# Reordered shared-PSUM step table, with matching per-engine reorder of LN2, quantization, output copy and Wo steps in a software-pipelined adaLN block

A Trainium2 kernel in raw Bass, reviewed for correctness before it was run.

## The reference

~~~python
import numpy as np
import jax
import jax.numpy as jnp
def _softmax(x, axis=-1):
    return jax.nn.softmax(x, axis=axis)
def _gelu(x):
    return jax.nn.gelu(x, approximate=True)
def _silu(x):
    return jax.nn.silu(x)
def _sigmoid(x):
    return jax.nn.sigmoid(x)
def _layernorm(x, axis=-1, eps=1e-05):
    m = jnp.mean(x, axis=axis, keepdims=True)
    v = jnp.var(x, axis=axis, keepdims=True)
    return (x - m) / jnp.sqrt(v + eps)
def _scatter_add(tgt, idx, src, axis=0):
    return tgt.at[idx].add(src)
def _segment_sum(src, seg, n):
    return jax.ops.segment_sum(src, seg, n)
kernel_name = 'mk_adaln_d1_jaxref_r8_62244c'
def setup_inputs(seed: int=0):
    np.random.seed(seed)
    _w = jnp.asarray
    def _L0_attn_setup():
        import jax, jax.numpy as jnp
        import numpy as np
        HEADS = 16
        DIM_HEAD = 64
        EPS = 1e-08
        key = jax.random.key(seed)
        ks = jax.random.split(key, 5)
        B, N, D = (2, 256, 128)
        inner = HEADS * DIM_HEAD
        return {'x': jax.random.normal(ks[0], (B, N, D), jnp.float32), 'Wq': jax.random.normal(ks[1], (D, inner), jnp.float32) * D ** (-0.5), 'Wkv': jax.random.normal(ks[2], (D, 2 * inner), jnp.float32) * D ** (-0.5), 'Wo': jax.random.normal(ks[3], (inner, D), jnp.float32) * inner ** (-0.5), 'bo': jax.random.normal(ks[4], (D,), jnp.float32) * 0.02}
    _L0_attn_in = _L0_attn_setup()
    def _L0_ffn_setup():
        import jax, jax.numpy as jnp
        import numpy as np
        BLOCK = 16
        _GRID = jnp.array([0.0, 0.5, 1.0, 1.5, 2.0, 3.0, 4.0, 6.0], dtype=jnp.float32)
        _MID = jnp.array([0.25, 0.75, 1.25, 1.75, 2.5, 3.5, 5.0], dtype=jnp.float32)
        def fp4_quant_dequant(x):
            shape = x.shape
            xb = x.reshape(shape[:-1] + (shape[-1] // BLOCK, BLOCK))
            scale = jnp.max(jnp.abs(xb), axis=-1, keepdims=True) / 6.0
            scale = jnp.maximum(scale, jnp.float32(1e-12))
            xn = xb / scale
            idx = jnp.searchsorted(_MID, jnp.abs(xn))
            q = _GRID[idx] * jnp.sign(xn) * scale
            return q.reshape(shape)
        def fp4_linear(x, w):
            xq = fp4_quant_dequant(x)
            wq = fp4_quant_dequant(w)
            return jnp.einsum('bsk,nk->bsn', xq, wq)
        key = jax.random.key(seed)
        k1, k2, k3, k4 = jax.random.split(key, 4)
        H, I = (128, 352)
        x = jax.random.normal(k1, (4, 512, H), dtype=jnp.float32)
        w_gate = jax.random.normal(k2, (I, H), dtype=jnp.float32) * 0.02
        w_up = jax.random.normal(k3, (I, H), dtype=jnp.float32) * 0.02
        w_down = jax.random.normal(k4, (H, I), dtype=jnp.float32) * 0.02
        return {'x': x, 'w_gate': w_gate, 'w_up': w_up, 'w_down': w_down}
    _L0_ffn_in = _L0_ffn_setup()
    _L0_c = _w((lambda *s: np.random.randn(*s).astype(np.float32) * 0.05)(32, 128))
    _L0_wmod = _w((lambda *s: np.random.randn(*s).astype(np.float32) * 0.05)(128, 6 * 128) * 128 ** (-0.5))
    _d = {'L0_attn_x': _L0_attn_in['x'], 'L0_attn_Wq': _L0_attn_in['Wq'], 'L0_attn_Wkv': _L0_attn_in['Wkv'], 'L0_attn_Wo': _L0_attn_in['Wo'], 'L0_attn_bo': _L0_attn_in['bo'], 'L0_ffn_w_gate': _L0_ffn_in['w_gate'], 'L0_ffn_w_up': _L0_ffn_in['w_up'], 'L0_ffn_w_down': _L0_ffn_in['w_down'], 'L0_c': _L0_c, 'L0_wmod': _L0_wmod}
    _x0 = _d['L0_attn_x']
    _d['L0_attn_x'] = jax.random.normal(jax.random.fold_in(jax.random.key(seed), 1), (32, 256, 128), dtype=_x0.dtype)
    del _x0
    return _d
def reference(L0_attn_x, L0_attn_Wq, L0_attn_Wkv, L0_attn_Wo, L0_attn_bo, L0_ffn_w_gate, L0_ffn_w_up, L0_ffn_w_down, L0_c, L0_wmod):
    def _L0_attn_ref(x, Wq, Wkv, Wo, bo):
        import jax, jax.numpy as jnp
        import numpy as np
        HEADS = 16
        DIM_HEAD = 64
        EPS = 1e-08
        B, N, D = x.shape
        H, Dh = (HEADS, DIM_HEAD)
        scale = Dh ** (-0.5)
        q = (x @ Wq).reshape(B, N, H, Dh).transpose(0, 2, 1, 3)
        kv = x @ Wkv
        k = kv[..., :H * Dh].reshape(B, N, H, Dh).transpose(0, 2, 1, 3)
        v = kv[..., H * Dh:].reshape(B, N, H, Dh).transpose(0, 2, 1, 3)
        s = jnp.einsum('bhid,bhjd->bhij', q * scale, k)
        gm = jax.lax.stop_gradient(jnp.max(s, axis=-1, keepdims=True))
        causal_mask = jnp.triu(jnp.ones((N, N), bool), 1)
        p = jnp.where(causal_mask, 0.0, jnp.exp(s - gm))
        num = jnp.einsum('bhij,bhjd->bhid', p, v)
        out = num / (jnp.sum(p, axis=-1, keepdims=True) + EPS)
        out = out.transpose(0, 2, 1, 3).reshape(B, N, H * Dh)
        return out @ Wo + bo
    def _L0_ffn_ref(x, w_gate, w_up, w_down):
        import jax, jax.numpy as jnp
        import numpy as np
        BLOCK = 16
        _GRID = jnp.array([0.0, 0.5, 1.0, 1.5, 2.0, 3.0, 4.0, 6.0], dtype=jnp.float32)
        _MID = jnp.array([0.25, 0.75, 1.25, 1.75, 2.5, 3.5, 5.0], dtype=jnp.float32)
        def fp4_quant_dequant(x):
            shape = x.shape
            xb = x.reshape(shape[:-1] + (shape[-1] // BLOCK, BLOCK))
            scale = jnp.max(jnp.abs(xb), axis=-1, keepdims=True) / 6.0
            scale = jnp.maximum(scale, jnp.float32(1e-12))
            xn = xb / scale
            idx = jnp.searchsorted(_MID, jnp.abs(xn))
            q = _GRID[idx] * jnp.sign(xn) * scale
            return q.reshape(shape)
        def fp4_linear(x, w):
            xq = fp4_quant_dequant(x)
            wq = fp4_quant_dequant(w)
            return jnp.einsum('bsk,nk->bsn', xq, wq)
        gate = fp4_linear(x, w_gate)
        y = fp4_linear(x, w_up)
        h = jax.nn.silu(gate) * y
        return fp4_linear(h, w_down)
    x = L0_attn_x
    mod = (_silu(L0_c) @ L0_wmod).reshape(L0_c.shape[0], 6, 1, -1)
    sa, ca, ga, sb, cb, gb = (mod[:, 0], mod[:, 1], mod[:, 2], mod[:, 3], mod[:, 4], mod[:, 5])
    ga = (2 * (ga >= 0) - 1) * jnp.maximum(jnp.abs(ga), 0.25)
    gb = (2 * (gb >= 0) - 1) * jnp.maximum(jnp.abs(gb), 0.25)
    h = _layernorm(x, axis=-1) * (1 + ca) + sa
    x = x + ga * _L0_attn_ref(h, L0_attn_Wq, L0_attn_Wkv, L0_attn_Wo, L0_attn_bo)
    h = _layernorm(x, axis=-1) * (1 + cb) + sb
    x = x + gb * _L0_ffn_ref(h, L0_ffn_w_gate, L0_ffn_w_up, L0_ffn_w_down)
    return x
_drawn_inputs = setup_inputs
def setup_inputs(seed=0):
    import zlib
    import numpy as np
    out = dict(_drawn_inputs(seed))
    spreads = {}
    factors = {'L0_attn_bo': 8.0, 'L0_ffn_w_gate': 8.0, 'L0_ffn_w_up': 8.0, 'L0_ffn_w_down': 8.0}
    for name, (base, spread) in spreads.items():
        noise = np.random.default_rng([zlib.crc32(name.encode()), seed]).standard_normal(out[name].shape)
        drawn = base * np.exp(spread * noise) if base else spread * noise
        out[name] = jnp.asarray(drawn.astype(out[name].dtype))
    for name, factor in factors.items():
        out[name] = (out[name] * factor).astype(out[name].dtype)
    return out
~~~

## The kernel before

This version passed the check below.

Parts that the change does not touch are left out, as marked.

~~~python
from contextlib import ExitStack
import concourse.bass as bass
from concourse import mybir
ALU = mybir.AluOpType
ACT = mybir.ActivationFunctionType
AX = mybir.AxisListType
F32 = mybir.dt.float32
BF16 = mybir.dt.bfloat16
F32R = mybir.dt.float32r
I32 = mybir.dt.int32
P = 128
BLOCK = 16
EXPONENT = 0x7F800000
ROUND = 1.5 * 2.0 ** 22
TIE_DOWN = 1.0 - 2.0 ** -23
MASKED = -1.0e38
SOFTMAX_EPS = 1e-8
LN_EPS = 1e-5
UNITS = 8
PAIRS = UNITS // 2
class Steps:
    def __init__(self, eng, sem, per_batch=0, batch=0, done=0):
# ... lines 23 to 27 left out
def spread(scales, blocks):
    return scales.unsqueeze(2).to_broadcast([P, blocks, BLOCK])
def both_tiles(row):
    return row.unsqueeze(1).to_broadcast([P, 2, P])
def by_block(t, blocks):
    return t[:, 0:blocks * BLOCK].rearrange("p (b k) -> p b k", k=BLOCK)
def quantize_scales(nc, step, src, blocks, amax, scale, inverse):
    step(nc.vector.tensor_reduce(amax[:, 0:blocks], by_block(src, blocks), AX.X, ALU.max, apply_absolute_value=True))
    step(nc.vector.tensor_scalar(scale[:, 0:blocks], amax[:, 0:blocks], 1.0 / 6.0, 1e-12, ALU.mult, ALU.max))
    step(nc.vector.reciprocal(inverse[:, 0:blocks], scale[:, 0:blocks]))
def quantize_magic(nc, step, src, blocks, inverse, y, magic):
# ... lines 39 to 42 left out
    step(nc.vector.tensor_scalar(magic[:, 0:n], magic[:, 0:n], 1.0, ROUND, ALU.max, ALU.mult))
def quantize_round(eng, step, dst, blocks, scale, y, magic, parts=(0, 1, 2)):
    n = blocks * BLOCK
    if 0 in parts:
# ... lines 47 to 51 left out
SCALE_STEPS, MAGIC_STEPS, ROUND_STEPS = 3, 3, 3
QUANT_STEPS = SCALE_STEPS + MAGIC_STEPS
LN_STEPS = 4
X1_STEPS = LN_STEPS + 2
def adaln_block(nc, x, w_q, w_kv, w_o, b_o, w_gate, w_up, w_down, cond, w_mod, out):
    B, N, D = x.shape
    INNER = w_q.shape[1]
    I = w_gate.shape[0]
    DH = INNER // (2 * UNITS)
    SCALE = float(DH) ** -0.5
    TILES = N // P
    KCH = [min(P, I - k) for k in range(0, I, P)]
    IP = P * len(KCH)
    assert D == P and TILES == 2 and DH == 64 and I % BLOCK == 0 and INNER == 8 * P
    HALF = INNER // 2
    WB = 2 * len(KCH) * P + I
    x_v = x.rearrange("b (t p) c -> b p t c", p=P)
    out_v = out.rearrange("b (t p) c -> b p t c", p=P)
    with ExitStack() as ctx:
        def sb(name, shape, dt=F32):
            return ctx.enter_context(nc.sbuf_tensor(name, shape, dt))
        def sem(name):
            return ctx.enter_context(nc.semaphore(name))
# ... lines 75 to 148 left out
        ps_s = ctx.enter_context(nc.psum_tensor("ps_s", [P, 4, 512], F32))
        ps_o = ctx.enter_context(nc.psum_tensor("ps_o", [P, 512], F32))
        ps_m = [ctx.enter_context(nc.psum_tensor(f"ps_m{n}", [P, 512], F32)) for n in range(3)]
        mod_rows = nc.dram_tensor("mod_rows", [B, 5, P], F32, kind="Internal").ap()
# ... lines 153 to 216 left out
        hq_steps = [sem(f"hq_steps{k}") for k in range(2)]
        xq_round = sem("xq_round")
        hq_round = [sem(f"hq_round{k}") for k in range(2)]
        y_ready = sem("y_ready")
        class Has:
            def __init__(self, i):
                known = isinstance(i, int)
                self.attn = not known or 0 <= i < B
                self.next = not known or -1 <= i < B - 1
                self.next2 = not known or -1 <= i < B - 2
                self.prev = not known or 0 <= i - 1 < B
                self.prev2 = not known or 0 <= i - 2 < B
                self.i = i
            def unit(self, u):
                return self.attn if u >= 0 else self.prev
            def after(self, u):
                return not isinstance(self.i, int) or UNITS * self.i + u >= 0
        def i_is(i, n):
            return isinstance(i, int) and i == n
        def iterations(eng, body, last=B - 1):
            for i in range(-1, 3):
                body(i)
            with eng.Fori(3, last) as i:
                body(i)
            for i in range(last, B + 2):
                body(i)
        PLACES = {
            (0, 3): ("xqt", 2, 0), (0, 4): ("v", 0, 0), (0, 7): ("gate", 2, 0), (0, 8): ("up", 2, 0),
            (1, 3): ("wo", 1, 0), (1, 4): ("gate", 2, 1), (1, 7): ("v", 0, 1), (1, 8): ("up", 2, 1),
            (2, 3): ("wo", 1, 1), (2, 4): ("v", 0, 2), (2, 7): ("v", 0, 3), (2, 8): ("xt", -1, 0),
            (3, 3): ("hqt", 2, 0), (3, 4): ("hqt", 2, 1), (3, 7): ("down", 2, 0), (3, 8): ("down", 2, 1)}
        for j in range(PAIRS):
            for g, n in enumerate((0, 2, 5)):
                PLACES[j, n] = ("t", 0, 3 * (j - 1) + g) if j > 0 else ("t", 1, 3 * (PAIRS - 1) + g)
            for k, n in enumerate((1, 6)):
                PLACES[j, n] = ("qk", 0, 2 * (j + 1) + k) if j < PAIRS - 1 else ("qk", -1, k)
        assert len(PLACES) == 9 * PAIRS
        WEIGHT_PLACES = [(0, 7), (0, 8), (1, 4)]
        def shared_steps(i):
            steps = []
            for at in ([i - 1] if not isinstance(i, int) or i > -1 else []) + [i]:
                for n, place in enumerate(sorted(PLACES)):
                    kind, behind, part = PLACES[place]
                    if i_is(at, 1) and place in WEIGHT_PLACES:
                        steps.append((at is i, place, "weights", 0, WEIGHT_PLACES.index(place), n % 3))
                    elif not isinstance(at, int) or 0 <= at - behind < B:
                        steps.append((at is i, place, kind, at - behind, part, n % 3))
            found = {}
            for n, (now, place, kind, b, part, bank) in enumerate(steps):
                if now:
                    same = [x for x in steps[:n] if x[5] == bank]
                    found[place] = (kind, b, part, bank, same[-1][2:5] if same else None)
            return found
        PARTS = {"qk": UNITS, "v": 4, "hqt": 2, "wo": 2, "down": 2, "xqt": 1, "xt": 1, "gate": 2, "up": 2,
                 "weights": 3}
        READ = {"qk": (qk_ready, UNITS), "v": (v_ready, 4), "hqt": (hqt_ready, 2), "wo": (wo_scaled, 2),
                "down": (down_scaled, 2), "xqt": (xqt_ready, 2), "xt": (ht_ready, 2), "gate": (gated, 2),
                "up": (h_ready, 2), "weights": (weights_ready, 6)}
        def bank_read(kind, b, part):
            if kind == "t":
                return pt_ready[part % 3], PAIRS * b + part // 3 + 1
            ready, per_batch = READ[kind]
            return ready, per_batch * b + (part + 1) * per_batch // PARTS[kind]
        T_ON_ACT = (2,)
        SETUP_CACT = 2
        SETUP_CT = SETUP_CACT + 1
        SETUP_MODT = SETUP_CT + 2 + 2
        SETUP_ATTN = SETUP_MODT + 1
        SETUP_ROWS = SETUP_ATTN + 2 + 2 + 2 * 4 + 1
        SETUP_SCALES = SETUP_ROWS + 4 + SCALE_STEPS
        SETUP_MAGIC = SETUP_SCALES + MAGIC_STEPS
        POOL_SETUP = 7
        block = ctx.enter_context(nc.Block())
        @block.sync
        def _(sp):
# ... lines 292 to 297 left out
            sp.dma_start(bo_rows[:, :], b_o.partition_broadcast(B)).then_inc(bo_in, 16)
            sp.dma_start(wo[:, :, :], w_o.rearrange("(u p) c -> p u c", p=P)).then_inc(wo_in, 16)
            for n, w in enumerate((w_gate, w_up)):
                for k, rows_k in enumerate(KCH):
# ... lines 302 to 304 left out
            def body(i):
                has = Has(i)
                for j in range(PAIRS):
# ... lines 308 to 318 left out
                    if j == 3 and has.attn:
                        if has.prev:
                            sp.wait_ge(xgb_ready, i)
                            sp.wait_ge(h2_ready, i)
                        sp.dma_start(x_res[:, :, :], x_v[i]).then_inc(res_loaded, 16)
                        sp.dma_start(mod_a[:, :, :], mod_rows[i, 0:4].partition_broadcast(P)).then_inc(mod_a_loaded, 16)
                    if j == 3 and has.prev2:
                        sp.wait_ge(y_ready, 2 * (i - 1))
# ... lines 327 to 330 left out
        def _(pool):
# ... lines 332 to 336 left out
            init(nc.gpsimd.tensor_copy(ident_b[:, :], ident[:, :]))
            init(nc.gpsimd.affine_select(out=later_b[:, :], in_=later_b[:, :], compare_op=ALU.is_ge, fill=MASKED, base=0,
                                         pattern=[[-1, P]], channel_multiplier=1))
            init(nc.gpsimd.memset(expo[:, :], -0.5))
            init(nc.gpsimd.memset(ln_eps[:, :], LN_EPS))
            def normalize(b, u):
                pool.wait_ge(rden_ready, UNITS * b + u + 1)
                for h in range(2):
                    for t in range(2):
                        cols = probs[:, u % 4, h, t * P:(1 + 2 * t) * P]
                        s = 2 * h + t
                        if s == 0:
                            nc.gpsimd.tensor_tensor(cols, cols, r_den[:, u % 4, 0:1].to_broadcast([P, P]), ALU.mult)
                        else:
                            ins = nc.gpsimd.tensor_scalar(cols, cols, r_den[:, u % 4, s:s + 1], 1.0, ALU.mult, ALU.mult)
                    ins.then_inc(probs_ready, 1)
            def rstd(b, steps, stats_ready, counts, mv, var, r):
                pool.wait_ge(stats_ready, counts)
                nc.gpsimd.tensor_tensor(var[:, :], mv[:, :, 1], ln_eps[:, :], ALU.add).then_inc(steps, 1)
                pool.wait_ge(steps, 2 * b + 1)
                nc.gpsimd.tensor_tensor(r[:, :], var[:, :], expo[:, :], ALU.pow).then_inc(steps, 1)
            def body(i):
                has = Has(i)
                for j in range(PAIRS):
                    if has.unit(2 * j - 1):
                        normalize(i, 2 * j - 1)
                    if j == 0 and has.prev2:
                        pool.wait_ge(xq_steps, QUANT_STEPS * (i - 1))
                        if not isinstance(i, int) or i > 2:
                            pool.wait_ge(xqt_full, i - 2)
                        quantize_round(nc.gpsimd, Steps(pool, xq_round, ROUND_STEPS, i - 2), xq, 2 * P // BLOCK, scale[0],
                                       qy[0], qm[0])
                    if j == 1 and has.prev:
                        pool.wait_ge(res_loaded, 16 * i)
                        pool.wait_ge(mod_a_loaded, 16 * i)
                        if has.prev2:
                            pool.wait_ge(x1_steps, X1_STEPS * (i - 2) + 2)
                            pool.wait_ge(kept, i - 1)
                        nc.gpsimd.tensor_tensor(x_gb[:, :, :], x_res[:, :, :], both_tiles(mod_a[:, 1, :]),
                                                ALU.add).then_inc(xgb_ready, 1)
                    if j == 1 and has.next:
                        rstd(i + 1, ln1_pool, ln1_steps, LN_STEPS * (i + 2), mv1, var1, rstd1)
                    if j in (2, 3) and has.prev2:
                        round_hidden(i - 2, j - 2)
                    if j == 3 and has.prev:
                        pool.wait_ge(xn2_ready, 2 * i)
                        xn2_v, h2a_v, h2_v = (t[:, :].rearrange("p (t c) -> p t c", t=2) for t in (xn2, h2a, h2))
                        nc.gpsimd.tensor_tensor(h2a_v, xn2_v, both_tiles(mod_a[:, 2, :]), ALU.mult).then_inc(h2a_ready, 1)
                        pool.wait_ge(h2a_ready, i)
                        if has.prev2:
                            pool.wait_ge(xq_steps, QUANT_STEPS * (i - 1))
                        nc.gpsimd.tensor_tensor(h2_v, h2a_v, both_tiles(mod_a[:, 3, :]), ALU.add).then_inc(h2_ready, 1)
                    if i_is(i, 0) and j > 0:
                        pool.wait_ge(setup_dve, SETUP_MAGIC)
                        quantize_round(nc.gpsimd, Steps(pool, weights_round, done=j - 1), wfq, WB // BLOCK, scale_w,
                                       qy_w, qm_w, parts=(j - 1,))
                    if has.attn:
                        normalize(i, 2 * j)
                    if j == 0 and has.prev2:
                        if not isinstance(i, int) or i > 2:
                            pool.wait_ge(y_ready, 2 * (i - 2))
                        pool.wait_ge(wo_scaled, 2 * (i - 1))
                        nc.gpsimd.tensor_tensor(x1_keep[:, :, :], attn[:, :, :], x_gb[:, :, :], ALU.add).then_inc(kept, 1)
                    if j == 2 and has.prev:
                        rstd(i - 1, ln2_pool, x1_steps, X1_STEPS * i, mv2, var2, rstd2)
            def round_hidden(b, k):
                pool.wait_ge(hq_steps[k], QUANT_STEPS * (b + 1))
                if not isinstance(b, int) or b > 0:
                    pool.wait_ge(hqt_full, 2 * b)
                quantize_round(nc.gpsimd, Steps(pool, hq_round[k], ROUND_STEPS, b), hq[:, k, :], I // BLOCK, scale[k + 1],
                               qy[k + 1], qm[k + 1])
            iterations(pool, body)
        @block.scalar
        def _(act):
            act.wait_ge(cond_in, 32)
            nc.scalar.activation(c_act[:, :], c_in[:, :], ACT.Tanh, scale=0.5).then_inc(setup_act, 1)
            act.wait_ge(wq_in, 16)
            nc.scalar.activation(wq_r[0][:, :], wq[:, :], ACT.Copy, scale=SCALE).then_inc(attn_high, 1)
            act.wait_ge(wk_in, 16)
            nc.scalar.copy(wkv_r[0][:, 0:INNER], wkv[:, 0:INNER]).then_inc(attn_high, 1)
            act.wait_ge(wv_in, 16)
            nc.scalar.copy(wkv_r[0][:, INNER:2 * INNER], wkv[:, INNER:2 * INNER]).then_inc(attn_high, 1)
            act.wait_ge(setup_dve, SETUP_MODT)
            def body(i):
                has = Has(i)
                shared = shared_steps(i)
                for j in range(PAIRS):
                    def shared_reads(n):
                        kind, b, k, bank, _ = shared.get((j, n), (None, 0, 0, 0, None))
                        if kind == "t" and k % 3 in T_ON_ACT:
                            act.wait_ge(pt_full, 3 * PAIRS * b + k + 1)
                            nc.scalar.copy(probs_t[:, 4 * (k % 3):4 * (k % 3) + 4, :],
                                           ps_m[bank][:, :].rearrange("p (c j) -> p c j", c=4)).then_inc(pt_ready[k % 3], 1)
                        elif kind == "qk":
                            act.wait_ge(qk_full, UNITS * b + k + 1)
                            nc.scalar.copy(qk[:, k % 4, :, :], ps_m[bank][:, :].rearrange("p (n j) -> p n j", n=2)
                                           ).then_inc(qk_ready, 1)
                        elif kind == "v":
                            act.wait_ge(v_full, 4 * b + k + 1)
                            half, t = k // 2, k % 2
                            nc.scalar.copy(v[:, t, half * HALF:(half + 1) * HALF], ps_m[bank][:, :]).then_inc(v_ready, 1)
                        elif kind == "hqt":
                            act.wait_ge(hqt_full, 2 * b + k + 1)
                            nc.scalar.copy(hq_t[:, k, :], ps_m[bank][:, 0:IP]).then_inc(hqt_ready, 1)
                        elif kind == "xt":
                            act.wait_ge(xt_full, b + 1)
                            for h in (h_t, h_r[0]):
                                nc.scalar.activation(h[:, :], ps_m[bank][:, 0:N], ACT.Identity,
                                                     bias=mod_t[:, 0, bass.ds(b, 1)],
                                                     scale=mod_t[:, 1, bass.ds(b, 1)]).then_inc(ht_ready, 1)
                        elif kind == "gate":
                            act.wait_ge(gate_full, 2 * b + k + 1)
                            nc.scalar.activation(th[:, k, :], ps_m[bank][:, 0:I], ACT.Tanh, scale=0.5).then_inc(tanh_ready, 1)
                    def out_copy():
                        if j == 2 and has.prev:
                            act.wait_ge(wo_full, 2 * i)
                        at = 2 * ((j - 2) % PAIRS)
                        act.wait_ge(o_full, PAIRS * i + j - 1)
                        nc.scalar.copy(o_t[:, at:at + 2, :], ps_o[:, :].rearrange("p (u j) -> p u j", u=2)).then_inc(ot_ready, 1)
                    def exponentials(u, h):
                        act.wait_ge(masked, 16 * i + 2 * u + h + 1)
                        if h == 0 and has.after(u - 4):
                            act.wait_ge(pt_full, 3 * PAIRS * i + 3 * (u // 2 - 1))
                        for t in range(2):
                            s = 2 * h + t
                            ins = nc.scalar.activation(
                                probs[:, u % 4, h, t * P:(1 + 2 * t) * P],
                                ps_s[:, 2 * (u % 2) + h, t * N:t * N + (1 + t) * P], ACT.Exp,
                                bias=neg_max[:, u % 4, s:s + 1], accum_out=den[:, u % 4, s:s + 1])
                        ins.then_inc(exp_done, 1)
                    has_out = has.unit(2 * (j - 2))
                    if has.attn:
                        exponentials(2 * j, 0)
                        exponentials(2 * j, 1)
                    if has_out and j == 1:
                        out_copy()
                    for n in (0, 1, 2, 3):
                        shared_reads(n)
                    if has.attn:
                        exponentials(2 * j + 1, 0)
                    shared_reads(4)
                    shared_reads(5)
                    if has.attn:
                        exponentials(2 * j + 1, 1)
                    for n in (6, 7, 8):
                        shared_reads(n)
                    if has_out and j != 1:
                        out_copy()
            iterations(act, body)
        @block.vector
        def _(dve):
            def split(step, src, parts):
                step(nc.vector.tensor_copy(parts[0], src))
                step(nc.vector.tensor_tensor(parts[1], src, parts[0], ALU.subtract))
            step = Steps(dve, setup_dve)
            dve.wait_ge(setup_act, 1)
            step(nc.vector.scalar_tensor_tensor(c_act[:, :], c_act[:, :], 1.0, c_in[:, :], ALU.add, ALU.mult))
            step(nc.vector.tensor_scalar(c_act[:, :], c_act[:, :], 0.5, None, ALU.mult))
            assert step.count == SETUP_CACT
            dve.wait_ge(setup_pe, 1)
            step(nc.vector.tensor_copy(c_t[:, :], ps_m[0][:, 0:B]))
            assert step.count == SETUP_CT
            dve.wait_ge(wq_in, 16)
            dve.wait_ge(attn_high, 1)
            step(nc.vector.scalar_tensor_tensor(wq_r[1][:, :], wq[:, :], SCALE, wq_r[0][:, :], ALU.mult, ALU.subtract))
            def low_part(n):
                cols = slice(n * INNER, (n + 1) * INNER)
                dve.wait_ge(wv_in if n else wk_in, 16)
                dve.wait_ge(attn_high, 2 + n)
                step(nc.vector.tensor_tensor(wkv_r[1][:, cols], wkv[:, cols], wkv_r[0][:, cols], ALU.subtract))
            low_part(0)
            dve.wait_ge(setup_pe, 4)
            step(nc.vector.tensor_copy(mod_t[:, 0, :], ps_m[0][:, 0:B]))
            step(nc.vector.tensor_scalar(mod_t[:, 1, :], ps_m[0][:, B:2 * B], 1.0, None, ALU.add))
            assert step.count == SETUP_MODT
            low_part(1)
# ... lines 513 to 528 left out
            def weight_scales():
                for n in range(2):
                    at = (n * len(KCH) + len(KCH) - 1) * P
                    step(nc.vector.memset(wf[KCH[-1]:P, at:at + P], 0.0))
                    step(nc.vector.memset(hq[:, n, I:IP], 0.0))
                dve.wait_ge(ffn_w_in, 16 * (2 * len(KCH) + 1))
                quantize_scales(nc, step, wf, WB // BLOCK, amax_w, scale_w, inv_w)
                assert step.count == SETUP_SCALES
            def body(i):
                has = Has(i)
                shared = shared_steps(i)
                def shared_reads(j, n):
                    kind, b, k, bank, _ = shared.get((j, n), (None, 0, 0, 0, None))
                    if kind == "t" and k % 3 not in T_ON_ACT:
                        dve.wait_ge(pt_full, 3 * PAIRS * b + k + 1)
                        nc.vector.tensor_copy(probs_t[:, 4 * (k % 3):4 * (k % 3) + 4, :],
                                              ps_m[bank][:, :].rearrange("p (c j) -> p c j", c=4)).then_inc(pt_ready[k % 3], 1)
# ... lines 546 to 556 left out
                    elif kind == "xqt":
                        dve.wait_ge(xqt_full, b + 1)
                        split(Steps(dve, xqt_ready, 2, b), ps_m[bank][:, 0:N], [w[:, :] for w in xq_r])
                    elif kind == "gate":
                        dve.wait_ge(tanh_ready, 2 * b + k + 1)
                        nc.vector.scalar_tensor_tensor(sg[:, k, :], th[:, k, :], 1.0, ps_m[bank][:, 0:I], ALU.add,
                                                       ALU.mult).then_inc(gated, 1)
                    elif kind == "up":
                        dve.wait_ge(up_full, 2 * b + k + 1)
                        dve.wait_ge(gated, 2 * b + k + 1)
                        nc.vector.scalar_tensor_tensor(hh[:, k, :], sg[:, k, :], 0.5, ps_m[bank][:, 0:I], ALU.mult,
                                                       ALU.mult).then_inc(h_ready, 1)
                    elif kind == "wo":
                        dve.wait_ge(wo_full, 2 * b + k + 1)
                        dve.wait_ge(mod_a_loaded, 16 * (b + 1))
                        if has.prev2:
                            dve.wait_ge(kept, i - 1)
                        nc.vector.tensor_tensor(attn[:, k, :], ps_m[bank][:, 0:P], mod_a[:, 0, :], ALU.mult).then_inc(wo_scaled, 1)
                        dve.wait_ge(wo_scaled, 2 * b + k + 1)
                        dve.wait_ge(xgb_ready, b + 1)
                        nc.vector.tensor_tensor(x1[:, k, :], attn[:, k, :], x_gb[:, k, :], ALU.add).then_inc(x1_steps, 1)
                    elif kind == "down":
                        dve.wait_ge(down_full, 2 * b + k + 1)
                        dve.wait_ge(mod_b_loaded, 16 * (b + 1))
                        nc.vector.tensor_tensor(ffn[:, k, :], ps_m[bank][:, 0:P], mod_b[:, :], ALU.mult).then_inc(down_scaled, 1)
                        dve.wait_ge(down_scaled, 2 * b + k + 1)
                        dve.wait_ge(kept, b + 1)
                        if not isinstance(b, int) or b > 0:
                            dve.wait_ge(stored, 16 * b)
                        nc.vector.tensor_tensor(y_out[:, k, :], ffn[:, k, :], x1_keep[:, k, :], ALU.add).then_inc(y_ready, 1)
                def normalized(dst, src, mv, r, ready):
                    for t in range(2):
                        nc.vector.scalar_tensor_tensor(dst[t], src[:, t, :], mv[:, t, 0:1], r[:, t:t + 1].to_broadcast([P, P]),
                                                       ALU.subtract, ALU.mult).then_inc(ready, 1)
                def layer_norm_stats(src, stats, mv, steps, done):
                    for t in range(2):
                        nc.vector.bn_stats(stats[:, t, :], src[:, t, :]).then_inc(steps, 1)
                    dve.wait_ge(steps, done + 2)
                    nc.vector.memset(tick[:, :], 0.0).then_inc(ticks, 1)
                    for t in range(2):
                        nc.vector.bn_aggr(mv[:, t, :], stats[:, t, :]).then_inc(steps, 1)
                def hidden_scales(b, k):
                    dve.wait_ge(h_ready, 2 * b + k + 1)
                    if not isinstance(b, int) or b > 0:
                        dve.wait_ge(hq_round[k], ROUND_STEPS * b)
                    quantize_scales(nc, Steps(dve, hq_steps[k], QUANT_STEPS, b), hh[:, k, :], I // BLOCK, amax[k + 1],
                                    scale[k + 1], inverse[k + 1])
                def hidden_magic(b, k):
                    quantize_magic(nc, Steps(dve, hq_steps[k], QUANT_STEPS, b, SCALE_STEPS), hh[:, k, :], I // BLOCK,
                                   inverse[k + 1], qy[k + 1], qm[k + 1])
                def maxima(u):
                    dve.wait_ge(s_full, UNITS * i + u + 1)
# ... lines 609 to 611 left out
                def denominators(u):
                    dve.wait_ge(exp_done, 16 * i + 2 * u + 2)
                    nc.vector.tensor_scalar(den_eps[:, u % 4, :], den[:, u % 4, :], SOFTMAX_EPS, None,
                                            ALU.add).then_inc(eps_added, 1)
                    dve.wait_ge(eps_added, UNITS * i + u + 1)
                    nc.vector.reciprocal(r_den[:, u % 4, :], den_eps[:, u % 4, :]).then_inc(rden_ready, 1)
                for j in range(PAIRS):
                    if has.unit(2 * j - 1):
                        denominators(2 * j - 1)
                    if has.attn:
                        maxima(2 * j)
                    if j == 3 and has.next:
                        dve.wait_ge(ht_ready, 2 * (i + 2))
                        nc.vector.tensor_tensor(h_r[1][:, :], h_t[:, :], h_r[0][:, :], ALU.subtract).then_inc(hr_ready, 1)
                    if has.attn:
                        maxima(2 * j + 1)
                    shared_reads(j, 0)
                    shared_reads(j, 2)
                    if has.attn:
                        denominators(2 * j)
                    if j in (1, 2) and has.prev2:
                        hidden_scales(i - 2, j - 1)
                    if j == 3 and has.prev:
                        dve.wait_ge(ln2_pool, 2 * i)
                        normalized([xn2[:, t * P:t * P + P] for t in range(2)], x1, mv2, rstd2, xn2_ready)
                    shared_reads(j, 3)
                    if j == 0 and has.next:
                        dve.wait_ge(x_loaded, 16 * (i + 2))
                        layer_norm_stats(x_in, stats1, mv1, ln1_steps, LN_STEPS * (i + 1))
                    if j == 1 and has.next:
                        dve.wait_ge(ln1_pool, 2 * (i + 2))
                        normalized([xn[:, t, :] for t in range(2)], x_in, mv1, rstd1, xn_ready)
                    shared_reads(j, 4)
                    shared_reads(j, 5)
                    if j in (1, 2) and has.prev2:
                        hidden_magic(i - 2, j - 1)
                    if j == 2 and has.prev:
                        dve.wait_ge(x1_steps, X1_STEPS * (i - 1) + 2)
                        layer_norm_stats(x1, stats2, mv2, x1_steps, X1_STEPS * (i - 1) + 2)
                    shared_reads(j, 7)
                    shared_reads(j, 8)
                    if j == 3 and has.prev:
                        dve.wait_ge(h2_ready, i)
                        if has.prev2:
                            dve.wait_ge(xq_round, ROUND_STEPS * (i - 1))
                        quantize_scales(nc, Steps(dve, xq_steps, QUANT_STEPS, i - 1), h2, 2 * P // BLOCK, amax[0], scale[0],
                                        inverse[0])
                        quantize_magic(nc, Steps(dve, xq_steps, QUANT_STEPS, i - 1, SCALE_STEPS), h2, 2 * P // BLOCK,
                                       inverse[0], qy[0], qm[0])
                    if j == 3 and i_is(i, -1):
                        modulation_rows()
                        weight_scales()
                    if j == 0 and i_is(i, 0):
                        quantize_magic(nc, step, wf, WB // BLOCK, inv_w, qy_w, qm_w)
                        assert step.count == SETUP_MAGIC
            iterations(dve, body)
        @block.tensor
        def _(pe):
            def transpose(dst, src, n=P):
                return nc.tensor.transpose(dst, src, ident[0:n, 0:n])
            pe.wait_ge(pool_setup, POOL_SETUP)
            pe.wait_ge(setup_dve, SETUP_CACT)
            transpose(ps_m[0][:, 0:B], c_act[:, :], B).then_inc(setup_pe, 1)
            pe.wait_ge(setup_dve, SETUP_CT)
            for n in range(2):
# ... lines 677 to 684 left out
            def matmul_parts(dst, left, right):
                for n, (l, r) in enumerate(((0, 1), (1, 0), (0, 0))):
                    mm = nc.tensor.matmul(dst, left[l], right[r], start=(n == 0), stop=(n == 2))
                return mm
            def shared_step(kind, b, k, bank):
# ... lines 690 to 714 left out
                elif kind == "weights":
                    if k == 0:
                        pe.wait_ge(weights_round, ROUND_STEPS)
                    for c, rows_c in enumerate(KCH):
                        if k < 2:
# ... lines 720 to 725 left out
                elif kind == "wo":
                    if i_is(b, 0):
                        pe.wait_ge(wo_in, 16)
                    pe.wait_ge(ot_ready, PAIRS * (b + 1))
                    for u in range(UNITS):
                        mm = nc.tensor.matmul(ps_m[bank][:, 0:P], o_t[:, u, k * P:(k + 1) * P], wo[:, u, :],
                                              start=(u == 0), stop=(u == UNITS - 1))
                    mm.then_inc(wo_full, 1)
                elif kind == "xqt":
                    pe.wait_ge(xq_round, ROUND_STEPS * (b + 1))
                    for t in range(2):
                        mm = transpose(ps_m[bank][:, t * P:(t + 1) * P], xq[:, t * P:(t + 1) * P])
                    mm.then_inc(xqt_full, 1)
                elif kind in ("gate", "up"):
                    n = 0 if kind == "gate" else 1
# ... lines 741 to 744 left out
                    matmul_parts(ps_m[bank][:, 0:I], [x[:, k * P:(k + 1) * P] for x in xq_r],
                                 [w[:, n, 0:I] for w in wgu_r]).then_inc(up_full if n else gate_full, 1)
                elif kind == "hqt":
                    pe.wait_ge(hq_round[k], ROUND_STEPS * (b + 1))
                    for c in range(len(KCH)):
                        mm = transpose(ps_m[bank][:, c * P:(c + 1) * P], hq[:, k, c * P:(c + 1) * P])
# ... lines 751 to 757 left out
            def body(i):
# ... lines 759 to 784 left out
                def values(j):
                    pair = (j - 2) % PAIRS
                    for g in range(3):
                        pe.wait_ge(pt_ready[g], PAIRS * i + j - 1)
                    if j >= 2:
                        pe.wait_ge(v_ready, 4 * i + 2)
                    elif not isinstance(i, int) or i > 0:
                        pe.wait_ge(v_ready, 4 * i)
                    if has.after(2 * (j - 3)):
                        pe.wait_ge(ot_ready, PAIRS * i + j - 2)
                    for k in range(2):
                        for n, (keys, q0) in enumerate(((0, 0), (1, P))):
                            for h in range(2):
                                col = (2 * (2 * pair + k) + h) * DH
# ... lines 799 to 802 left out
                    mm.then_inc(o_full, 1)
                for j in range(PAIRS):
                    if has.attn:
                        scores(2 * j)
                        scores(2 * j + 1)
                    if has.unit(2 * (j - 2)):
                        values(j)
                    if has.attn:
                        mask(2 * j, 0)
                        mask(2 * j, 1)
                    at_place(j, 0)
                    at_place(j, 1)
                    if has.attn:
                        mask(2 * j + 1, 0)
                        mask(2 * j + 1, 1)
                    for n in range(2, 9):
                        at_place(j, n)
            iterations(pe, body)
_INS = ["L0_attn_x", "L0_attn_Wq", "L0_attn_Wkv", "L0_attn_Wo", "L0_attn_bo", "L0_ffn_w_gate", "L0_ffn_w_up",
        "L0_ffn_w_down", "L0_c", "L0_wmod"]
def kernel(**inputs):
    import numpy as np
    import concourse.bacc as bacc
    from concourse.bass_utils import run_bass_kernel_spmd
    nc = bacc.Bacc("TRN2", target_bir_lowering=False, num_devices=1)
    arrays, args = {}, []
    for name in _INS:
        a = np.ascontiguousarray(inputs[name])
        arrays[name] = a
        args.append(nc.dram_tensor(name, a.shape, mybir.dt.from_np(a.dtype), kind="ExternalInput").ap())
    out = nc.dram_tensor("out", arrays["L0_attn_x"].shape, F32, kind="ExternalOutput").ap()
    adaln_block(nc, *args, out)
    result = run_bass_kernel_spmd(nc, [arrays], core_ids=[0])
    return result.results[0]["out"]
~~~

## The change

The rewrite replaces the hand-numbered `PLACES` table with a per-pair `SHARED` list, so that pairs may hold different numbers of steps while three PSUM banks still rotate. Both `wo` steps move to the end of pair 1. That lets the FP4 rounding of `xq` finish inside the same iteration instead of spilling into the next. The vector, scalar and GpSimd streams are reordered to follow the new table, and the scalar engine's wait on `wo_full` is dropped because `wo` now precedes `values(2)`.

~~~diff
--- before.py
+++ after.py
@@ -239,20 +239,23 @@
             with eng.Fori(3, last) as i:
                 body(i)
             for i in range(last, B + 2):
                 body(i)
-        PLACES = {
-            (0, 3): ("xqt", 2, 0), (0, 4): ("v", 0, 0), (0, 7): ("gate", 2, 0), (0, 8): ("up", 2, 0),
-            (1, 3): ("wo", 1, 0), (1, 4): ("gate", 2, 1), (1, 7): ("v", 0, 1), (1, 8): ("up", 2, 1),
-            (2, 3): ("wo", 1, 1), (2, 4): ("v", 0, 2), (2, 7): ("v", 0, 3), (2, 8): ("xt", -1, 0),
-            (3, 3): ("hqt", 2, 0), (3, 4): ("hqt", 2, 1), (3, 7): ("down", 2, 0), (3, 8): ("down", 2, 1)}
-        for j in range(PAIRS):
-            for g, n in enumerate((0, 2, 5)):
-                PLACES[j, n] = ("t", 0, 3 * (j - 1) + g) if j > 0 else ("t", 1, 3 * (PAIRS - 1) + g)
-            for k, n in enumerate((1, 6)):
-                PLACES[j, n] = ("qk", 0, 2 * (j + 1) + k) if j < PAIRS - 1 else ("qk", -1, k)
-        assert len(PLACES) == 9 * PAIRS
-        WEIGHT_PLACES = [(0, 7), (0, 8), (1, 4)]
+        SHARED = (
+            ("t0", "qk0", "t1", ("v", 0, 0), ("xqt", 2, 0), "qk1", "t2", ("gate", 2, 0), ("v", 0, 1)),
+            ("t0", "qk0", "t1", ("up", 2, 0), ("gate", 2, 1), "t2", "qk1", ("up", 2, 1), ("wo", 1, 0), ("wo", 1, 1)),
+            ("t0", "qk0", "t1", ("v", 0, 2), ("hqt", 2, 0), "t2", "qk1", ("v", 0, 3), ("xt", -1, 0)),
+            ("t0", "qk0", "t1", ("hqt", 2, 1), "t2", "qk1", ("down", 2, 0), ("down", 2, 1)))
+        def place_of(j, step):
+            part = int(step[-1]) if isinstance(step, str) else 0
+            if not isinstance(step, str):
+                return step
+            if step[0] == "t":
+                return ("t", 0, 3 * (j - 1) + part) if j > 0 else ("t", 1, 3 * (PAIRS - 1) + part)
+            return ("qk", 0, 2 * (j + 1) + part) if j < PAIRS - 1 else ("qk", -1, part)
+        PLACES = {(j, n): place_of(j, step) for j in range(PAIRS) for n, step in enumerate(SHARED[j])}
+        assert len(PLACES) % 3 == 0
+        WEIGHT_PLACES = [(0, 7), (1, 3), (1, 4)]
         def shared_steps(i):
             steps = []
             for at in ([i - 1] if not isinstance(i, int) or i > -1 else []) + [i]:
                 for n, place in enumerate(sorted(PLACES)):
@@ -359,14 +362,8 @@
                 has = Has(i)
                 for j in range(PAIRS):
                     if has.unit(2 * j - 1):
                         normalize(i, 2 * j - 1)
-                    if j == 0 and has.prev2:
-                        pool.wait_ge(xq_steps, QUANT_STEPS * (i - 1))
-                        if not isinstance(i, int) or i > 2:
-                            pool.wait_ge(xqt_full, i - 2)
-                        quantize_round(nc.gpsimd, Steps(pool, xq_round, ROUND_STEPS, i - 2), xq, 2 * P // BLOCK, scale[0],
-                                       qy[0], qm[0])
                     if j == 1 and has.prev:
                         pool.wait_ge(res_loaded, 16 * i)
                         pool.wait_ge(mod_a_loaded, 16 * i)
                         if has.prev2:
@@ -375,31 +372,37 @@
                         nc.gpsimd.tensor_tensor(x_gb[:, :, :], x_res[:, :, :], both_tiles(mod_a[:, 1, :]),
                                                 ALU.add).then_inc(xgb_ready, 1)
                     if j == 1 and has.next:
                         rstd(i + 1, ln1_pool, ln1_steps, LN_STEPS * (i + 2), mv1, var1, rstd1)
-                    if j in (2, 3) and has.prev2:
-                        round_hidden(i - 2, j - 2)
-                    if j == 3 and has.prev:
+                    if j == 2 and has.prev:
+                        rstd(i - 1, ln2_pool, x1_steps, X1_STEPS * i, mv2, var2, rstd2)
+                    if j in (1, 3) and has.prev2:
+                        round_hidden(i - 2, (j - 1) // 2)
+                    if i_is(i, 0) and j > 0:
+                        pool.wait_ge(setup_dve, SETUP_MAGIC)
+                        quantize_round(nc.gpsimd, Steps(pool, weights_round, done=j - 1), wfq, WB // BLOCK, scale_w,
+                                       qy_w, qm_w, parts=(j - 1,))
+                    if has.attn:
+                        normalize(i, 2 * j)
+                    if j == 0 and has.prev2:
+                        if not isinstance(i, int) or i > 2:
+                            pool.wait_ge(y_ready, 2 * (i - 2))
+                        pool.wait_ge(wo_scaled, 2 * (i - 1))
+                        nc.gpsimd.tensor_tensor(x1_keep[:, :, :], attn[:, :, :], x_gb[:, :, :], ALU.add).then_inc(kept, 1)
+                    if j == 2 and has.prev:
                         pool.wait_ge(xn2_ready, 2 * i)
                         xn2_v, h2a_v, h2_v = (t[:, :].rearrange("p (t c) -> p t c", t=2) for t in (xn2, h2a, h2))
                         nc.gpsimd.tensor_tensor(h2a_v, xn2_v, both_tiles(mod_a[:, 2, :]), ALU.mult).then_inc(h2a_ready, 1)
                         pool.wait_ge(h2a_ready, i)
                         if has.prev2:
                             pool.wait_ge(xq_steps, QUANT_STEPS * (i - 1))
                         nc.gpsimd.tensor_tensor(h2_v, h2a_v, both_tiles(mod_a[:, 3, :]), ALU.add).then_inc(h2_ready, 1)
-                    if i_is(i, 0) and j > 0:
-                        pool.wait_ge(setup_dve, SETUP_MAGIC)
-                        quantize_round(nc.gpsimd, Steps(pool, weights_round, done=j - 1), wfq, WB // BLOCK, scale_w,
-                                       qy_w, qm_w, parts=(j - 1,))
-                    if has.attn:
-                        normalize(i, 2 * j)
-                    if j == 0 and has.prev2:
-                        if not isinstance(i, int) or i > 2:
-                            pool.wait_ge(y_ready, 2 * (i - 2))
-                        pool.wait_ge(wo_scaled, 2 * (i - 1))
-                        nc.gpsimd.tensor_tensor(x1_keep[:, :, :], attn[:, :, :], x_gb[:, :, :], ALU.add).then_inc(kept, 1)
-                    if j == 2 and has.prev:
-                        rstd(i - 1, ln2_pool, x1_steps, X1_STEPS * i, mv2, var2, rstd2)
+                    if j == 3 and has.prev:
+                        pool.wait_ge(xq_steps, QUANT_STEPS * i)
+                        if has.prev2:
+                            pool.wait_ge(xqt_full, i - 1)
+                        quantize_round(nc.gpsimd, Steps(pool, xq_round, ROUND_STEPS, i - 1), xq, 2 * P // BLOCK, scale[0],
+                                       qy[0], qm[0])
             def round_hidden(b, k):
                 pool.wait_ge(hq_steps[k], QUANT_STEPS * (b + 1))
                 if not isinstance(b, int) or b > 0:
                     pool.wait_ge(hqt_full, 2 * b)
@@ -447,10 +450,8 @@
                         elif kind == "gate":
                             act.wait_ge(gate_full, 2 * b + k + 1)
                             nc.scalar.activation(th[:, k, :], ps_m[bank][:, 0:I], ACT.Tanh, scale=0.5).then_inc(tanh_ready, 1)
                     def out_copy():
-                        if j == 2 and has.prev:
-                            act.wait_ge(wo_full, 2 * i)
                         at = 2 * ((j - 2) % PAIRS)
                         act.wait_ge(o_full, PAIRS * i + j - 1)
                         nc.scalar.copy(o_t[:, at:at + 2, :], ps_o[:, :].rearrange("p (u j) -> p u j", u=2)).then_inc(ot_ready, 1)
                     def exponentials(u, h):
@@ -463,26 +464,28 @@
                                 probs[:, u % 4, h, t * P:(1 + 2 * t) * P],
                                 ps_s[:, 2 * (u % 2) + h, t * N:t * N + (1 + t) * P], ACT.Exp,
                                 bias=neg_max[:, u % 4, s:s + 1], accum_out=den[:, u % 4, s:s + 1])
                         ins.then_inc(exp_done, 1)
-                    has_out = has.unit(2 * (j - 2))
                     if has.attn:
                         exponentials(2 * j, 0)
                         exponentials(2 * j, 1)
-                    if has_out and j == 1:
+                    first = 5 if j == 2 else 4
+                    for n in range(first):
+                        shared_reads(n)
+                    if has.attn:
+                        exponentials(2 * j + 1, 0)
+                    for n in range(first, 6):
+                        shared_reads(n)
+                    if j == 1 and has.prev:
                         out_copy()
-                    for n in (0, 1, 2, 3):
+                    if has.attn:
+                        exponentials(2 * j + 1, 1)
+                    for n in range(6, 8):
                         shared_reads(n)
-                    if has.attn:
-                        exponentials(2 * j + 1, 0)
-                    shared_reads(4)
-                    shared_reads(5)
-                    if has.attn:
-                        exponentials(2 * j + 1, 1)
-                    for n in (6, 7, 8):
+                    if j != 1 and has.unit(2 * (j - 2)):
+                        out_copy()
+                    for n in range(8, len(SHARED[j])):
                         shared_reads(n)
-                    if has_out and j != 1:
-                        out_copy()
             iterations(act, body)
         @block.vector
         def _(dve):
             def split(step, src, parts):
@@ -625,40 +628,43 @@
                         nc.vector.tensor_tensor(h_r[1][:, :], h_t[:, :], h_r[0][:, :], ALU.subtract).then_inc(hr_ready, 1)
                     if has.attn:
                         maxima(2 * j + 1)
                     shared_reads(j, 0)
+                    if j == 2 and has.prev:
+                        dve.wait_ge(x1_steps, X1_STEPS * (i - 1) + 2)
+                        layer_norm_stats(x1, stats2, mv2, x1_steps, X1_STEPS * (i - 1) + 2)
                     shared_reads(j, 2)
+                    shared_reads(j, 3)
                     if has.attn:
                         denominators(2 * j)
-                    if j in (1, 2) and has.prev2:
-                        hidden_scales(i - 2, j - 1)
-                    if j == 3 and has.prev:
-                        dve.wait_ge(ln2_pool, 2 * i)
-                        normalized([xn2[:, t * P:t * P + P] for t in range(2)], x1, mv2, rstd2, xn2_ready)
-                    shared_reads(j, 3)
+                    shared_reads(j, 4)
+                    if j == 1 and has.prev2:
+                        hidden_scales(i - 2, 0)
                     if j == 0 and has.next:
                         dve.wait_ge(x_loaded, 16 * (i + 2))
                         layer_norm_stats(x_in, stats1, mv1, ln1_steps, LN_STEPS * (i + 1))
+                    if j == 1 and has.prev2:
+                        hidden_magic(i - 2, 0)
+                    if j == 2 and has.prev2:
+                        hidden_scales(i - 2, 1)
+                    if j == 2 and has.prev:
+                        dve.wait_ge(ln2_pool, 2 * i)
+                        normalized([xn2[:, t * P:t * P + P] for t in range(2)], x1, mv2, rstd2, xn2_ready)
+                    if j == 2 and has.prev2:
+                        hidden_magic(i - 2, 1)
                     if j == 1 and has.next:
                         dve.wait_ge(ln1_pool, 2 * (i + 2))
                         normalized([xn[:, t, :] for t in range(2)], x_in, mv1, rstd1, xn_ready)
-                    shared_reads(j, 4)
-                    shared_reads(j, 5)
-                    if j in (1, 2) and has.prev2:
-                        hidden_magic(i - 2, j - 1)
-                    if j == 2 and has.prev:
-                        dve.wait_ge(x1_steps, X1_STEPS * (i - 1) + 2)
-                        layer_norm_stats(x1, stats2, mv2, x1_steps, X1_STEPS * (i - 1) + 2)
-                    shared_reads(j, 7)
-                    shared_reads(j, 8)
                     if j == 3 and has.prev:
                         dve.wait_ge(h2_ready, i)
                         if has.prev2:
                             dve.wait_ge(xq_round, ROUND_STEPS * (i - 1))
                         quantize_scales(nc, Steps(dve, xq_steps, QUANT_STEPS, i - 1), h2, 2 * P // BLOCK, amax[0], scale[0],
                                         inverse[0])
                         quantize_magic(nc, Steps(dve, xq_steps, QUANT_STEPS, i - 1, SCALE_STEPS), h2, 2 * P // BLOCK,
                                        inverse[0], qy[0], qm[0])
+                    for n in range(5, len(SHARED[j])):
+                        shared_reads(j, n)
                     if j == 3 and i_is(i, -1):
                         modulation_rows()
                         weight_scales()
                     if j == 0 and i_is(i, 0):
@@ -814,9 +820,9 @@
                     at_place(j, 1)
                     if has.attn:
                         mask(2 * j + 1, 0)
                         mask(2 * j + 1, 1)
-                    for n in range(2, 9):
+                    for n in range(2, len(SHARED[j])):
                         at_place(j, n)
             iterations(pe, body)
 _INS = ["L0_attn_x", "L0_attn_Wq", "L0_attn_Wkv", "L0_attn_Wo", "L0_attn_bo", "L0_ffn_w_gate", "L0_ffn_w_up",
         "L0_ffn_w_down", "L0_c", "L0_wmod"]
~~~

## The check

The check is the build for the chip, then a run in the instruction-level simulator with its race detector on. The run must end, and the outputs must be finite and agree with the reference within bounds. The ways it can end:

A. it passes
B. a data race: two accesses to the same memory (SBUF, PSUM or DRAM) that nothing orders, a PSUM bank conflict among them
C. a semaphore race: a wait that different increments can meet, or an increment or clear that is not ordered with a wait and can change what the wait sees
D. deadlock or hang: instructions wait on each other for ever, whether the build finds the cycle, the simulator stops, or the run times out
E. NaN or inf turns up in an output or on the way
F. wrong values: finite, but they differ from the reference by more than the check allows
G. a read of memory that was never written or still holds another tile's data, or an access out of bounds
H. the build refuses the kernel: no space, an operand or instruction that the hardware rules do not allow, or a check of the builder such as low-precision accumulation
I. the chip stops the program with an error

## The review, before the run

**Bank rotation.** The `SHARED` rows have 9, 10, 9 and 8 entries, 36 in all. The position mod 3 is therefore stable across iterations. Walking every position against its predecessor three places back gives a reader that has already been reached each time:
- (0,7) gate follows xqt in bank 1.
- (1,6) qk follows up0 in bank 0, which DVE reads at n=3.
- (1,9) wo1 follows qk1 in bank 0, which ACT reads at n=6.
- - (2,7) v follows hqt0 in bank 2, which ACT reads at n=4.
- (3,6) down follows hqt1 in bank 1.
- (0,1) of the next iteration follows down0.

**Coverage.** ACT visits n = 0..len-1 for every j. DVE skips only n=1, which is always `qk`. The orders t0<t1<t2, qk0<qk1, v0..v3 and gate0, up0, gate1, up1 are kept, so the cumulative counts still name the right step.

**Setup and tail.** In iteration -1 `xt` now lands in bank 0, where setup left `mod_t`. DVE's `mod_t` reads are `step`s before the loop. The transpose takes `xn`, which DVE writes later, so the reads come first provided the omitted `xt` code waits for `xn`. The omitted modulation-row reads cannot be confirmed. However, the old table already used all three `ps_m` banks in iteration -1. At i=1 the weight places (0,7), (1,3), (1,4) coincide with absent gate/up steps (b=-1) and are read by DVE at n=7, 3, 4. Iterations 32 and 33 find valid predecessors.

**Removed `wo_full` wait (least trusted).** `out_copy` at j=2 overwrites `o_t[:, 0:2]`, which `wo` of batch i-1 reads. `wo` is now at (1,8) and (1,9), ahead of `values(2)` on PE, and `out_copy` waits `o_full >= 4i+1` from `values(2)`. The Trainium skill's PSUM page says matmuls start and complete in program order, so that count implies `wo` has finished. The earlier kernel already relied on this: DVE rewrites `probs_t` after waiting only on `pt_full`.

**`wo` against the last output copy.** PE waits `ot_ready >= 4i`, raised by `out_copy` at j=1. ACT reaches that after n=5, and PE needs nothing later from ACT before (1,8). No cycle.

**LN2 chain at j=2.** x1 is finished at (1,8) and (1,9).
- DVE raises `x1_steps` to 6i after reading t0.
- - Pool has already done `normalize(2)`, which t0 needs, and runs `rstd` after `normalize(3)`.
- DVE does `denominators(4)`, then waits `ln2_pool >= 2i`.
- Pool does `normalize(4)`, then waits `xn2_ready >= 2i`.

Each wait looks backwards. Rewriting `xn2` is safe because DVE waited `h2_ready` in the previous iteration.

**xq.** Pool at j=3 waits `xq_steps >= 6i`, which completes batch i-1, and `xqt_full >= i-1`, the previous transpose at (0,4). It raises `xq_round` to 3i. PE at i+1 needs 3(b+1) = 3i. DVE's wait of 3(i-1) before reusing `scale[0]`, `qy[0]`, `qm[0]` covers batch i-2. `h2` is rewritten only after `xq_steps >= 6(i-1)`.

**Hidden quantization.** Up0 at (1,3) precedes `hidden_scales(i-2, 0)`, and Pool rounds at j=1 before hqt0 at (2,4). Up1 at (1,7) precedes the j=2 scales, and Pool rounds at j=3 before hqt1 at (3,3). The `hq_round` and `hqt_full` guards refer to the previous batch.

**Other reuse.**
- `v` half 1 is written at (2,3) and (2,7), after `values(1)`; half 0 is written after the previous `values(3)`.
- `h_r` is replaced by `xt` at (2,8), after the last qk and v.
- `attn`, `x_gb` and `x1_keep` keep their `kept`, `wo_scaled` and `y_ready` guards.
- `mod_a` is reloaded after `h2_ready >= i`, which follows every reader.
- ACT's `xt` read feeds DVE's `ht_ready` wait at j=3, and that read needs only earlier work.

Arithmetic, shapes, dtypes and allocations are untouched.

Chances: A 90%, B 4%, C 1%, D 3%, E 0.3%, F 1%, G 0.3%, H 0.3%, I 0.1%.

Forecast: A.

## The result

The version passed the check. It also gave the right result on a Trainium2 chip.

## Which parts matter

Each of these was run through the same check:

- the change without its part at lines 379 to 401 (from `if j in (2, 3) and has.prev2:`) of the kernel before: deadlocked ("DeadlockException: Deadlock detected! / simulate(): machine quiescent with 36 timeline(s) still parked — deadlock: /   core 0 I-1589: parked on SemWait { wait: SyncWait { sync_type: semaphore, id: 129, ant_name: Some("xqt_full"), wait_mode: sem_ge_imm, wait_value: Some(1), wait_reg: None }, receive_overhead_ns: 7 }")
- the change without its part at lines 629 to 641 (from `shared_reads(j, 2)`) of the kernel before: deadlocked ("DeadlockException: Deadlock detected! / simulate(): machine quiescent with 31 timeline(s) still parked — deadlock: /   core 0 I-1566: parked on SemWait { wait: SyncWait { sync_type: semaphore, id: 126, ant_name: Some("pt_full"), wait_mode: sem_ge_imm, wait_value: Some(16), wait_reg: None }, receive_overhead_ns: 7 }")

## Why

The table is the base. The four `SHARED` rows hold 9, 10, 9 and 8 steps, 36 together, so `n % 3` keeps rotating over the three banks across iterations. `shared_steps` still finds the previous user of a bank as `same[-1][2:5]`, and each previous user is read by ACT or DVE at a point those engines reach without needing the new user.

**Dropped `wo_full` wait.** At j=2 `out_copy` overwrites `o_t[:, 0:2]`, which `wo` of the previous batch reads. In the old table `wo` part 1 stood at (2,3), after `values(2)` on PE, so `o_full` alone did not cover it. Now both parts stand at (1,8) and (1,9), before `values(2)`. `act.wait_ge(o_full, PAIRS * i + j - 1)` is met by the last matmul of `values(2)`. The Trainium skill's PSUM page has matmuls starting and completing in program order, so `wo` is done by then. With part 1 left at (2,3) and the wait gone, `o_full` would not have covered it. The cover would have rested on ACT's waits for later steps, such as `qk_full` for (2,6), a step that PE issues after (2,3) and that ACT reads before `out_copy` (not run).

**The LN2 chain inside pair 2.** DVE takes the x1 statistics after (2,0) and brings `x1_steps` to 6i. Pool runs `rstd`, then `normalize(i, 4)`, then waits `xn2_ready >= 2i`. DVE writes `xn2` in the same pair, after `denominators(4)`. Had DVE kept `normalized` for `xn2` at j=3, its (3,0) read would come first in its stream. The (3,2) read, which would also come before it, needs unit 5, which Pool normalizes only after the `xn2_ready` wait, so a cycle would be expected (not run alone).

**The xq rounding.** Pool at j=3 waits `xq_steps >= 6i` and `xqt_full >= i - 1`. PE transposes that batch at (0,4) of the next iteration, after `xq_round` reaches 3i. DVE's `xq_round >= 3(i - 1)` guards `qy[0]`, `qm[0]` and `scale[0]`.

The first partial run restores Pool lines 379 to 401, while the old rounding at j=0 stays deleted, so nothing raises `xq_round`. The parked wait, `xqt_full` at 1, fits DVE's `dve.wait_ge(xqt_full, b + 1)` for batch 0. DVE waits for PE's transposes, and PE waits for `xq_round >= 3`.

**Reads at n=4.** The second partial run restores DVE lines 629 to 641, which loses `shared_reads(j, 4)`, the hidden magic steps and the x1 statistics. The parked value 16 is 12·1 + 3 + 1: batch 1, k=3, the step `t0` at (2,0) of iteration 1. That step has table position 19, bank 1. Its predecessor there is weights part 2 at (1,4), because (1,7) is empty in that iteration. ACT has no branch for weights, so DVE must be the reader. Its read at (1,4) comes earlier in its stream than (2,0) and was lost. PE, short of `weights_ready >= 6`, then cannot fill (2,0) while DVE waits there. PE's bank wait is in lines left out, so that link is inferred.

**Weight places.** (0,7), (1,3) and (1,4) carry gate and up, which are absent at i=1. Keeping the old (0,8) would have replaced `v` part 1 of batch 1 and left `v_ready` short (not run).

**v.** Half 0 is rewritten at (0,3) and (0,8), after the previous `values(3)`. Half 1 waits until (2,3), after `values(1)`.

Both partial runs drop work altogether. They show that the parts must go together. They do not test the exact order chosen, nor the removed wait; those rest on the code and on the pass.

## On a chip

The version also gave the right result on a Trainium2 chip, so no failure is left to explain. A simulator pass alone leaves open whether `o_full` really implies that `wo` has finished reading `o_t`. The skill's PSUM page supports that (matmuls complete in program order), but one correct chip run does not exercise every timing.

## The review in hindsight

The forecast was right. The deciding step was under "Removed `wo_full` wait (least trusted)": it placed `wo` at (1,8) and (1,9) "ahead of `values(2)` on PE" and let `o_full >= 4i+1` stand in for the dropped wait. It also supplied a precedent, DVE rewriting `probs_t` after `pt_full` alone.

The bank walk, the LN2 chain and the xq counts were worked with numbers, and they agree with the partial runs. "read by DVE at n=7, 3, 4" for the weight places names the read at n=4 whose loss best explains the second run's deadlock. "PE at i+1 needs 3(b+1) = 3i" names the count that the first run could never reach. No real flaw stands out.

## What to carry to other kernels

When steps move between engine streams, check that every step kept in one engine's list still has its producer and its reader in the others: both partial runs deadlocked with half of a move missing. Decode the parked semaphore value back to batch, part and place, then work out what the engine that should have raised the count is itself waiting for: in both runs that engine was PE, and the missing step was on another engine. Before dropping a wait that protects a buffer a matmul reads, check that a remaining wait's count can be reached only once that reader has completed, as here, where it is reached only by a matmul that comes after that reader in PE's program.
